# A change to a kernel

A Trainium2 kernel in raw Bass for eight cores. Each change is traced through the code before it is run; then its result is given, and at the end why.

## The inputs

The reference program's inputs, by name, type and shape, before any split over the cores:

~~~text
L0_attn_x: float32 [4, 1024, 128]
L0_attn_Wq: float32 [6, 128, 128]
L0_attn_bq: float32 [6, 128]
L0_attn_Wk: float32 [6, 128, 128]
L0_attn_bk: float32 [6, 128]
L0_attn_Wv: float32 [6, 128, 128]
L0_attn_bv: float32 [6, 128]
L0_attn_Wo: float32 [6, 128, 128]
L0_attn_bo: float32 [6, 128]
L0_attn_omega: float32 [6, 8, 8]
L0_attn_g1: float32 [6, 128]
L0_attn_be1: float32 [6, 128]
L0_attn_W1: float32 [6, 128, 512]
L0_attn_bf1: float32 [6, 512]
L0_attn_W2: float32 [6, 512, 128]
L0_attn_bf2: float32 [6, 128]
L0_attn_g2: float32 [6, 128]
L0_attn_be2: float32 [6, 128]
L0_ffn_qweights: int32 [6, 128, 128]
L0_ffn_scales: float32 [6, 128, 8]
L0_ffn_biases: float32 [6, 128]
L0_ffn_lora_a: float32 [6, 32, 128]
L0_ffn_lora_b: float32 [6, 128, 32]
L0_ffn_ln_gamma: float32 [3, 128]
L0_ffn_ln_beta: float32 [3, 128]
~~~

## The kernel

This version passes the check below. Parts that the changes do not touch are left out, as marked.

~~~python
import concourse.bass as bass
from concourse import mybir
from contextlib import ExitStack
F32 = mybir.dt.float32
F32R = mybir.dt.float32r
I32 = mybir.dt.int32
ACT = mybir.ActivationFunctionType
ALU = mybir.AluOpType
CORES = 8
LAYERS, HEADS, D, FF, DH, M2 = 6, 16, 128, 512, 8, 8
SEQUENCES, LENGTH = 4, 1024
CH = 128
HALF = CH // 2
CPT = 2
TOK = CPT * CH
NBLK = LENGTH // TOK
OWN = NBLK // 2
TASKS = LAYERS * NBLK
PREFIX = range(TASKS - NBLK, TASKS - OWN)
HT_ = HEADS // 2
SLOT = 16
DEN = 8
FT = FF // 128
QBLK = 3
NW = 2 * QBLK
# ... lines 26 to 29 left out
S_X = float(DH) ** -0.25
# ... lines 31 to 33 left out
ITERATIONS = range(-1, TASKS)
STEADY = [("LK", 0, (1,)), ("VP", 0, (3,)), ("XD", 3, (6,)), ("T", 1, (7,)), ("W1b", 2, (4,)), ("SC0", 0, (0, 1, 2, 3)),
# ... lines 36 to 44 left out
START_BANK, TABLES_BANK = 2, 5
# ... lines 46 to 57 left out
def prior(t, back=1):
# ... lines 59 to 66 left out
def count_fills():
    found, held_before, n, held = {}, {}, {}, {}
    order = [(step, it - lag) for it in ITERATIONS for step, lag, _ in STEADY if runs(step, it - lag)]
# ... lines 70 to 80 left out
NORMS = [("in", p) for p in range(NBLK)] + [
    (what, p) for what in ("attn", "x1", *(f"q{k}" for k in range(QBLK)), "h") for p in range(OWN)]
NORM = {what: n for n, what in enumerate(NORMS)}
CENTRED = {NORM[what, p]: n + 1 for n, (what, p) in enumerate((w, p) for w, p in NORMS if w in ("attn", "h"))}
# ... lines 85 to 102 stand in the diff
    def sem(name):
        return ctx.enter_context(nc.semaphore(name))
    with ctx:
        XI = sb("x_in_tok", [128, NBLK, CPT, D])
# ... lines 107 to 133 stand in the diff
        QB = sb("q_bias_row", [1, NW, D])
        QBS = sb("q_bias_sum", [1, D])
        QBC = sb("q_bias_first_two", [128, 1])
        GATE = sb("prefix_gate", [128, 1])
        IDN = sb("identity", [128, 128])
# ... lines 139 to 141 left out
        PARM = sb("head_parity", [128, 2])
        PB = sb("other_head_bias", [128, 2])
        NHALF = sb("minus_half", [128, CPT])
        OMR = sb("omega_rows", [DH, LAYERS, M2])
# ... lines 146 to 181 left out
        NMV = sb("norm_mean_var", [128, NBUF, CPT, 2])
        NVE = sb("norm_var_eps", [128, NBUF, CPT])
# ... lines 184 to 193 stand in the diff
        P = ctx.enter_context(nc.psum_tensor("banks", [128, 8, 512], F32))
        def rows(table, l):
            return table[:, l, :].unsqueeze(1).to_broadcast([128, CPT, D])
        def half(step, t, i=0):
            return P[:, banks_of(step, t)[0], TOK * i:TOK * i + TOK]
        def chunks(step, t):
            return half(step, t).rearrange("p (s e) -> p s e", s=CPT)
        def whole(step, t):
            return P[:, banks_of(step, t)[0], :]
        def attn_bank(s):
            return P[:, ATTN_BANK + s, 0:TOK].rearrange("p (f i) -> p f i", f=2)
        def by_chunk(ap):
# ... lines 206 to 213 stand in the diff
            return P[0:32, 1 + w // 4, D * (w % 4):D * (w % 4) + D]
        def weight_bank(w):
            return P[:, 3 if w < 4 else 1, D * (w % 4):D * (w % 4) + D]
        def q_half(what, p):
            bank, i = what
            return P[:, 4 * p + bank, TOK * i:TOK * i + TOK]
# ... lines 220 to 239 stand in the diff
        wf_hi = sem("w_1_hi_ready"); wf_lo = sem("w_1_lo_ready")
        dq_step = sem("dequantised"); lb_full = sem("lora_b_full"); lb_ready = sem("lora_b_ready")
# ... lines 242 to 252 left out
        kv_masked = sem("chunk_state_ready"); state_0 = sem("state_first_ready"); state_1 = sem("state_second_ready")
# ... lines 254 to 261 left out
        hf_ready = [sem(f"h_feat_ready_{p}") for p in range(OWN)]
        l1_full = [sem(f"first_product_full_{p}") for p in range(OWN)]
# ... lines 264 to 271 stand in the diff
            wait(eng, drained[banks_of(step, t)[0]], FILL[step, t])
        def claim(eng, step, t, which=slice(None)):
            for bank, held in list(zip(banks_of(step, t), HELD_BEFORE[step, t]))[which]:
                if held is not None and held[0] in ("SC0", "SC1"):
                    eng.wait_ge(scores_masked, 4 * nth(held[1]) - (3 if held[0] == "SC0" else 1) + bank // 2)
                elif held is not None and held[0] == "AV":
                    eng.wait_ge(o_copied, nth(held[1]))
                elif held is not None:
                    emptied(eng, *held)
        def attended(eng, t):
            if full_task(t):
                eng.wait_ge(av_done, nth(t))
        def column(name, n):
            return COL[:, COLUMNS[name] + n:COLUMNS[name] + n + 1]
        def v_pair(buf, s, t, g):
            heads = VP[:, buf, s, HT_ * t:HT_ * t + HT_, :].rearrange("p (a b) (q c) -> p a (b q) c", b=2, c=SLOT)
            return heads[:, g, 0::3, :]
# ... lines 289 to 352 stand in the diff
                    ins.then_inc(filled[banks_of(step, t)[0]], 1)
                def keep_warm(n, bank=WARM_BANK):
                    for _ in range(n):
                        nc.tensor.matmul(P[:, bank, 0:CH], IDN[:, :], IDN[:, :], start=True, stop=True)
                def scores(t, f):
# ... lines 358 to 361 left out
                    first, second = slice(0, HALF), slice(HALF, CH)
# ... lines 363 to 379 left out
                def attend(t):
# ... lines 381 to 384 left out
                    pe.wait_ge(state_0, t + 1)
# ... lines 386 to 396 left out
                    for f in range(2):
                        for par in range(2):
                            for s in range(CPT):
                                at = 0 if s else 2 * CH
# ... lines 401 to 418 left out
                def key_values(t):
                    claim(pe, "KV", t)
                    emptied(pe, "KT", t)
                    if t == 0:
                        pe.wait_ge(consts, ALL_CONSTS)
                        pe.wait_ge(col_ready, 1)
# ... lines 425 to 461 left out
                def attention_by_token(t):
                    claim(pe, "T", t)
                    pe.wait_ge(o_copied, nth(t))
                    for s in range(CPT):
                        for f in range(2):
                            at = CH * (2 * s + f)
                            ins = nc.tensor.transpose(whole("T", t)[:, at:at + CH], OS[:, s, f, :], IDN[:, :])
                    fill("T", t, ins)
                def keys_by_token(t):
                    claim(pe, "KT", t)
                    emptied(pe, "LK", t)
                    for s in range(CPT):
                        for f in range(2):
                            at = CH * (2 * s + f)
                            ins = nc.tensor.transpose(whole("KT", t)[:, at:at + CH], PK[:, t % 2, f, CH * s:CH * s + CH],
                                                      IDN[:, :])
                    fill("KT", t, ins)
                def attention_by_feature(t):
                    emptied(pe, "T", t)
# ... lines 481 to 487 stand in the diff
                    transposes(t, "HT", N1[:, t % 2])
                def first_product(t, step, tiles):
# ... lines 490 to 493 left out
                    for i, f in enumerate(tiles):
                        for n, (w, h) in enumerate(((WFH, HFH), (WFH, HFL), (WFL, HFH))):
                            ins = nc.tensor.matmul(half(step, t, i), w[:, l % 2, 128 * f:128 * f + 128], h[:, buf, :],
                                                   start=(n == 0), stop=(n == 2))
                    fill(step, t, ins)
# ... lines 499 to 505 stand in the diff
                        for f in range(FT):
                            ins = nc.tensor.matmul(chunks("W2", t)[:, s, :], Y[:, t % 2, f, CH * s:CH * s + CH],
                                                   WD[:, l, f, :], start=(f == 0), stop=(f == FT - 1))
                    fill("W2", t, ins)
                def x_by_feature(t):
# ... lines 511 to 513 left out
                    else:
# ... lines 515 to 521 stand in the diff
                    pe.wait_ge(om_in, 16)
                    pe.wait_ge(rep_ready, 1)
# ... lines 524 to 533 stand in the diff
                        logits(it, "LK", 1)
                        values(it)
                    if feeds(it - 3):
# ... lines 537 to 542 stand in the diff
                        first_product(it - 2, "W1b", (2, 3))
# ... lines 544 to 565 left out
                    if full_task(it - 1):
# ... lines 567 to 576 stand in the diff
                def lora_weights(first, last):
                    pe.wait_ge(dq_step, 2)
                    pe.wait_ge(lb_ready, 1)
                    for w in range(first, last):
                        nc.tensor.matmul(weight_bank(w), QW[:, w, :], IDN[:, :], start=True, stop=False)
# ... lines 582 to 601 left out
                def add_row(what, row, p):
                    first = what[1] == 0 or what == SUM
# ... lines 604 to 641 left out
                def end():
# ... lines 643 to 657 left out
                    pe.wait_ge(qb_in, 16)
# ... lines 659 to 699 left out
                    for p in range(OWN):
                        add_second(QBLK - 1, p)
                pe.wait_ge(consts, IDENTITY)
                keep_warm(WARM_UP)
                for it in ITERATIONS:
                    layers(it)
# ... lines 706 to 718 stand in the diff
                def lines_squares(t, step, n):
                    full(act, step, t)
                    if n == 0:
                        if prior(t) is not None:
                            full(act, "LQ", prior(t))
                    elif t > 0:
                        full(act, "LK", t - 1)
                    if t == 0:
                        act.wait_ge(bias_done, 1)
# ... lines 728 to 754 left out
                def keys_by_token(t):
# ... lines 756 to 759 left out
                    if t == 0:
                        act.wait_ge(gate_in, 16)
                    drain("KT", t, nc.scalar.activation(KTK[:, t % 2].rearrange("p s f i -> p (s f i)"), whole("KT", t),
                                                        ACT.Identity, scale=scale))
                def attn_copy(t):
# ... lines 765 to 767 left out
                    nc.scalar.activation(OS[:, :].rearrange("p s f i -> p s (f i)"), P[:, ATTN_BANK:ATTN_BANK + CPT, 0:TOK],
                                         ACT.Copy).then_inc(o_copied, 1)
                def attention_features(t):
# ... lines 771 to 773 left out
                    drain("AT", t, nc.scalar.activation(by_chunk(AF[:, :]), chunks("AT", t), ACT.Copy))
                def x_features(t):
                    full(act, "XD", t)
                    to, hi = by_chunk(XT[:, t % NBLK, :]), by_chunk(XH[:, t % 2, :])
                    if t in INPUTS:
                        nc.scalar.activation(hi, chunks("XD", t), ACT.Copy)
                        drain("XD", t, nc.scalar.activation(to, chunks("XD", t), ACT.Copy))
# ... lines 781 to 791 left out
                def hidden_layer(t, step, tiles):
                    full(act, step, t)
                    if prior(t, 2) is not None:
                        full(act, "W2", prior(t, 2))
                    for i, f in enumerate(tiles):
# ... lines 797 to 805 stand in the diff
                        ins = nc.scalar.activation(LBT[:, w[0]:w[-1] + 1, :].rearrange("p w d -> p (w d)"),
                                                   P[0:32, 1 + n, 0:D * len(w)], ACT.Copy)
                    ins.then_inc(lb_ready, 1)
                def lora_weights(n):
                    w = range(0, 4) if n == 0 else range(4, NW)
                    act.wait_ge(we_full, n + 1)
                    nc.scalar.activation(WE[:, w[0]:w[-1] + 1, :].rearrange("p w d -> p (w d)"),
                                         P[:, 1 if n else 3, 0:D * len(w)], ACT.Copy).then_inc(we_ready, 1)
                def second_weight_rows():
                    act.wait_ge(wr_full, 1)
                    nc.scalar.activation(WR[:, :, :].rearrange("p w d -> p (w d)"),
                                         P[:, WEIGHT_ROWS_BANK, 0:D * (QBLK - 1)], ACT.Copy).then_inc(wr_ready, 1)
                def folded_weights():
                    act.wait_ge(wm_full, 1)
                    nc.scalar.activation(WM[:, :, :].rearrange("p w d -> p (w d)"),
                                         P[:, FOLDED_BANK, 0:D * (QBLK - 1)], ACT.Copy).then_inc(wm_ready, 1)
                def layers(it):
# ... lines 823 to 844 left out
                    if full_task(it - 1):
# ... lines 846 to 860 stand in the diff
                def h_by_features(p):
                    act.wait_ge(ht_full[p], 1)
                    nc.scalar.activation(HF[:, 0, p, :], q_half(H_T, p), ACT.Copy).then_inc(hf_ready[p], 1)
# ... lines 864 to 868 left out
                def gelu(k, p):
                    act.wait_ge(gt_full[p], k + 1)
                    nc.scalar.activation(GF[:, k % 2, p, :], q_half(G_T, p), ACT.Gelu, bias=column("ln_b", k),
                                         scale=column("ln_g", k)).then_inc(gelu_done[p], 1)
# ... lines 873 to 899 left out
            def _(dve):
                nc.vector.memset(VP[:, :, :, :, :], 0.0).then_inc(zeroed, 1)
                def statistics(n, src):
                    for s in range(CPT):
                        nc.vector.bn_stats(NST[:, s, :], src[:, s, :]).then_inc(n_stats, 1)
# ... lines 905 to 917 left out
                def omega_by_head():
                    dve.wait_ge(consts, HEAD_ROWS)
                    dve.wait_ge(om_full, 1)
                    nc.vector.tensor_tensor(om[0:64, :, :, 0, :],
                                            omega_bank().unsqueeze(2).to_broadcast([64, LAYERS, HT_, M2]),
                                            HM8[0:64, :].unsqueeze(1).unsqueeze(3).to_broadcast([64, LAYERS, HT_, M2]),
                                            ALU.mult).then_inc(om_step, 1)
                def logit_weights():
# ... lines 926 to 928 left out
                    nc.vector.tensor_scalar(OM[64:128, :, :].rearrange("p l (h c) -> p l h c", h=HT_),
                                            HM8[64:128, :].unsqueeze(1).unsqueeze(3)
                                            .to_broadcast([64, LAYERS, HT_, 2 * M2]),
                                            -0.5, None, ALU.mult).then_inc(om_step, 1)
                def parities():
                    dve.wait_ge(consts, HEAD_BLOCKS)
                    heads = BDM[:, :].rearrange("p (g a c) -> p a g c", a=2, c=SLOT)[:, :, :, 0]
                    nc.vector.tensor_reduce(PARM[:, :], heads, mybir.AxisListType.X, ALU.add).then_inc(par_ready, 1)
# ... lines 937 to 945 stand in the diff
                    attended(dve, t - 2)
                    dve.wait_ge(scores_full, 4 * (nth(t) - 1) + 2 * f + pair + 1)
                    banks = slice(2 * pair, 2 * pair + 2)
                    nc.vector.tensor_tensor(SM[:, t % 2, f, banks, :], P[:, banks, 0:3 * CH],
                                            MASK[:, :, :].rearrange("p a i -> p (a i)").unsqueeze(1)
                                            .to_broadcast([128, 2, 3 * CH]), ALU.mult).then_inc(scores_masked, 1)
                def divide(t):
# ... lines 953 to 955 left out
                    nc.vector.tensor_scalar(DN[:, 0, :], o[:, :, DEN], DEN_EPS, None, ALU.add).then_inc(den_step, 1)
# ... lines 957 to 961 left out
                    nc.vector.tensor_tensor(AK[:, :, :].rearrange("p s (h d) -> p (s h) d", d=DH), o[:, :, 0:DH],
                                            DN[:, 1, :].unsqueeze(2).to_broadcast([128, CPT * HEADS, DH]),
                                            ALU.mult).then_inc(drained[banks_of("T", t)[0]], 1)
                def statistics_1(t):
# ... lines 966 to 972 left out
                    nc.vector.tensor_scalar(VE1[:, buf, :], MV1[:, buf, :, 1], LN_EPS, None, ALU.add).then_inc(var_1, 1)
                def statistics_2(t):
# ... lines 975 to 981 left out
                    nc.vector.tensor_scalar(VE2[:, buf, :], MV2[:, buf, :, 1], LN_EPS, None, ALU.add).then_inc(var_2, 1)
# ... lines 983 to 1000 left out
                def add_state(t):
                    full(dve, "KV", t)
                    buf = t % 2
                    own = PARM[:, :].unsqueeze(1).unsqueeze(3).to_broadcast([128, 2 * CPT, 2, SLOT])
# ... lines 1005 to 1010 left out
                    if t % NBLK == 0:
                        nc.vector.tensor_copy(SF[:, buf, 0], KVM[:, 0]).then_inc(state_0, 1)
                    else:
                        nc.vector.tensor_tensor(SF[:, buf, 0], SF[:, 1 - buf, 1], KVM[:, 0], ALU.add).then_inc(state_0, 1)
                    dve.wait_ge(state_0, t + 1)
                    attended(dve, t - 1)
# ... lines 1017 to 1023 stand in the diff
                    if t >= 2:
                        full(dve, "KV", t - 2)
                    for s in range(CPT):
# ... lines 1027 to 1033 stand in the diff
                    dve.wait_ge(xk_ready, fed(t - NBLK))
                    nc.vector.tensor_tensor(R1[:, t % 2], chunks("WO", t), XK[:, t % NBLK], ALU.add) \
                        .then_inc(drained[banks_of("WO", t)[0]], 1)
                    emptied(dve, "WO", t)
                    statistics_1(t)
                def feed_forward_sum(t):
                    full(dve, "W2", t)
                    dve.wait_ge(h1b_ready, nth(t))
                    nc.vector.tensor_tensor(R2[:, t % 2], chunks("W2", t), H1B[:, t % 2], ALU.add) \
                        .then_inc(drained[banks_of("W2", t)[0]], 1)
                    emptied(dve, "W2", t)
                    statistics_2(t)
                def h1_lo(t):
                    emptied(dve, "HT", t)
                    nc.vector.tensor_tensor(HFL[:, t % 2, :], HF1[:, :], HFH[:, t % 2, :].bitcast(F32), ALU.subtract) \
                        .then_inc(hf_lo, 1)
                def input_normalised(p):
                    dve.wait_ge(x_in[p], 32)
# ... lines 1052 to 1058 stand in the diff
                    v = QW[:, :, :].rearrange("p w (g c) -> p w g c", c=16)
                    nc.vector.tensor_tensor(v, v, QSC[:, :, :].unsqueeze(3).to_broadcast([128, NW, 8, 16]), ALU.mult) \
                        .then_inc(dq_step, 1)
                def layers(it):
# ... lines 1063 to 1086 left out
                    if it == O1 - 1:
                        second_biases()
# ... lines 1089 to 1095 stand in the diff
                    ins.then_inc(gain_out, 1)
                def output_bias(p):
                    t = TASKS - OWN + p
# ... lines 1099 to 1123 left out
                def input_statistics(p):
                    dve.wait_ge(n_out, NORM["attn", p] + 1)
# ... lines 1126 to 1133 left out
                def second_biases():
                    nc.vector.tensor_tensor(QBC[:, :], column("qb", 1), column("qb", 3), ALU.add).then_inc(qbc_ready, 1)
                    dve.wait_ge(qb_in, 16)
                    nc.vector.tensor_tensor(QBS[:, :], QB[:, 1, :], QB[:, 3, :], ALU.add).then_inc(qbs_step, 1)
                    dve.wait_ge(qbs_step, 1)
                    nc.vector.tensor_tensor(QBS[:, :], QBS[:, :], QB[:, 5, :], ALU.add).then_inc(qbs_ready, 1)
# ... lines 1140 to 1177 left out
                        output(p)
                dve.wait_ge(consts, IDENTITY)
# ... lines 1180 to 1186 stand in the diff
                other_head_bias()
                for it in ITERATIONS:
                    layers(it)
                end()
            @block.gpsimd
            def _(pool):
                def select(t, op, pattern, base, mult, fill, n):
                    pool.wait_ge(consts, n)
                    pool.affine_select(out=t, in_=t, compare_op=op, fill=fill, base=base, pattern=pattern,
                                       channel_multiplier=mult).then_inc(consts, 1)
# ... lines 1197 to 1200 left out
                def weights_qk_lo(l):
                    pool.wait_ge(wq_hi, l + 1)
                    nc.gpsimd.tensor_tensor(WQL[:, l % 2, :], WQK[:, l, :], WQH[:, l % 2, :].bitcast(F32), ALU.subtract) \
                        .then_inc(wq_lo, 1)
                def weights_1_lo(l):
                    pool.wait_ge(wf_hi, l + 1)
                    nc.gpsimd.tensor_tensor(WFL[:, l % 2, :], WF[:, l, :], WFH[:, l % 2, :].bitcast(F32), ALU.subtract) \
                        .then_inc(wf_lo, 1)
# ... lines 1209 to 1211 left out
                def layer_rstd_2(t):
                    pool.wait_ge(var_2, nth(t))
# ... lines 1214 to 1220 stand in the diff
                    pool.wait_ge(norm_2, n)
                    own = XK[:, t % NBLK]
                    nc.gpsimd.tensor_tensor(own, N2[:, t % 2], rows(G2, l), ALU.mult).then_inc(gain_2, 1)
                    pool.wait_ge(gain_2, n)
                    nc.gpsimd.tensor_tensor(own, own, rows(BE2, l), ALU.add).then_inc(xk_ready, 1)
# ... lines 1226 to 1229 left out
                def h1_tokens(t):
# ... lines 1231 to 1234 left out
                    nc.gpsimd.tensor_tensor(H1B[:, buf], N1[:, buf], rows(G1, l), ALU.mult).then_inc(gain_1, 1)
                    pool.wait_ge(gain_1, n)
                    nc.gpsimd.tensor_tensor(H1B[:, buf], H1B[:, buf], rows(BE1, l), ALU.add).then_inc(h1b_ready, 1)
                def layers(it):
# ... lines 1239 to 1252 left out
                    if it == 0:
                        weights_1_lo(0)
                        h1_table(0)
                    elif it > 0 and (it + 1) % NBLK == 0 and l < LAYERS:
# ... lines 1257 to 1267 stand in the diff
                    h1_tokens(O1)
                    rstd(NORM["attn", 0])
                    layer_rstd_2(O1)
# ... lines 1271 to 1281 stand in the diff
                pool.memset(NHALF[:, :], -0.5).then_inc(consts, 1)
                select(IDN[:, :], ALU.not_equal, [[-1, 128]], 0, 1, 1.0, 2)
# ... lines 1284 to 1304 left out
                            pool.memset(VP[:, buf, s, par::2, SLOT * par + DEN], 1.0).then_inc(consts, 1)
# ... lines 1306 to 1331 stand in the diff
~~~

## The check

Each version is built for the chip and then run in the instruction-level simulator with its race detector on. The run must end, and the outputs must be finite and agree with the reference within bounds. A version can fail by a data race, a semaphore race, a deadlock, NaN or inf, wrong values, a read of memory that it has not written, or a refusal by the build. The simulator fills memory that was never written with NaN and refuses most reads of bytes that still belong to an earlier tile. The race detector takes semaphore waits and drains, with what follows from them, as order. Queue order serves between TensorE's matmuls and transposes, except in the row-tile case below; on another engine it does not order a compute instruction's write after an earlier compute instruction's read, whatever the distance. It also counts as data races, when nothing orders them, two engines on one PSUM bank and 32-partition quadrant, reads included; two matmuls from different row tiles of one tiling mode into one bank and quadrant; and two Pool instructions in which different Q7 cores both read or both write the same 16 partitions, the cores being counted from each operand's start partition. A wait on an engine's compute instruction covers its earlier compute instructions. Most reads of SBUF or PSUM bytes last written under another tensor's name are refused, padding included.

## Change 1, to the kernel above

~~~diff
--- before.py
+++ after.py
@@ -85,18 +85,18 @@
 NBUF = 4
 COLUMNS, at = {}, 0
 for name, n in (("g1", LAYERS), ("be1", LAYERS), ("g2", LAYERS), ("be2", LAYERS), ("bf1", LAYERS * FT),
-                ("ln_g", QBLK), ("ln_b", QBLK), ("qb", NW)):
+                ("ln_g", QBLK), ("ln_b", QBLK), ("qb", NW), ("bq", LAYERS), ("bk", LAYERS)):
     COLUMNS[name] = at
     at += n
 NCOL = at
 IDENTITY, HEAD_ROWS, HEAD_BLOCKS, CAUSAL = 3, 8, 12, 14
 ALL_CONSTS = CAUSAL + 2 * CPT * 2
-ROWS_HERE = 16 * 6
+ROWS = ("bv", "bv", "bo", "g1", "be1", "bf2", "g2", "be2")
+EARLY_ROWS = 3
 def wait(eng, sem, value):
     if value > 0:
         eng.wait_ge(sem, value)
-def sandwich(nc, gate, x, Wq, bq, Wk, bk, Wv, bv, Wo, bo, omega, g1, be1, W1, bf1, W2, bf2, g2, be2,
-             qw, qscale, qbias, lora_a, lora_b, ln_g, ln_b, out):
+def sandwich(nc, gate, x, w_attn, w_ffn, layer_rows, tables, omega, q_int, q_scales_b, lora_a, q_bias, out):
     ctx = ExitStack()
     def sb(name, shape, dt=F32):
         return ctx.enter_context(nc.sbuf_tensor(name, shape, dt))
@@ -107,27 +107,17 @@
         XK = sb("x_tok", [128, NBLK, CPT, D])
         XT = sb("x_feat", [128, NBLK, TOK])
         X1 = sb("x1_tok", [128, OWN, CPT, D])
-        WQK = sb("w_qk", [128, LAYERS, 2 * D])
+        WA = sb("w_attn", [128, LAYERS, 4 * D])
         WQH = sb("w_qk_hi", [128, 2, 2 * D], F32R)
         WQL = sb("w_qk_lo", [128, 2, 2 * D], F32R)
         OM = sb("w_logits", [128, LAYERS, D])
         TABLES = sb("tables_by_row", [NCOL, D])
         COL = sb("tables_by_feature", [128, NCOL])
-        BQKR = sb("b_qk_by_row", [2 * LAYERS, D])
         BQK = sb("b_qk", [128, 2 * LAYERS])
-        WV = sb("w_v", [128, LAYERS, D])
-        WO = sb("w_o", [128, LAYERS, D])
-        WF = sb("w_1", [128, LAYERS, FF])
+        WFD = sb("w_ffn", [128, LAYERS, 2, FF])
         WFH = sb("w_1_hi", [128, 2, FF], F32R)
         WFL = sb("w_1_lo", [128, 2, FF], F32R)
-        WD = sb("w_2", [128, LAYERS, FT, D])
-        BV = sb("bv_rows", [128, LAYERS, D])
-        BO = sb("bo_rows", [128, LAYERS, D])
-        G1 = sb("g1_rows", [128, LAYERS, D])
-        BE1 = sb("be1_rows", [128, LAYERS, D])
-        BF2 = sb("bf2_rows", [128, LAYERS, D])
-        G2 = sb("g2_rows", [128, LAYERS, D])
-        BE2 = sb("be2_rows", [128, LAYERS, D])
+        LROWS = sb("layer_rows", [128, LAYERS, len(ROWS), D])
         WE = sb("w_eff", [128, NW, D])
         WR = sb("w_eff_rows", [128, QBLK - 1, D])
         WM = sb("w_eff_folded", [128, QBLK - 1, D])
@@ -184,10 +174,16 @@
         NRS = sb("norm_rstd", [128, NBUF, CPT])
         QI = sb("q_int", [128, NW, D], I32)
         QW = sb("q_weights", [128, NW, D])
-        QSC = sb("q_scales", [128, NW, 8])
+        QSB = sb("q_scales_lora_b", [128, NW * (8 + 32)])
         LA = sb("lora_a", [32, NW, D])
-        LB = sb("lora_b", [128, NW, 32])
         LBT = sb("lora_b_by_rank", [32, NW, D])
+        WQK, WV, WO = WA[:, :, 0:2 * D], WA[:, :, 2 * D:3 * D], WA[:, :, 3 * D:4 * D]
+        WF = WFD[:, :, 0, :]
+        WD = WFD[:, :, 1, :].rearrange("p l (t d) -> p l t d", t=FT)
+        BV = LROWS[:, :, 0:CPT, :]
+        BO, G1, BE1, BF2, G2, BE2 = (LROWS[:, :, ROWS.index(name), :] for name in ("bo", "g1", "be1", "bf2", "g2", "be2"))
+        QSC = QSB[:, 0:NW * 8].rearrange("p (w g) -> p w g", w=NW)
+        LB = QSB[:, NW * 8:NW * (8 + 32)].rearrange("p (w r) -> p w r", w=NW)
         HF = XN[:, :, :, :].rearrange("p (b q) s f -> p b q (s f)", q=OWN)
         RQ, NQ = KTK[:, 0], KTK[:, 1]
         GF = QS[:, :, :].rearrange("p (b q) i -> p b q i", q=OWN)
@@ -206,8 +202,6 @@
             return ap.rearrange("p (s e) -> p s e", s=CPT)
         def omega_bank():
             return P[0:HT_ * DH, START_BANK, 0:LAYERS * M2].rearrange("p (l m) -> p l m", l=LAYERS)
-        def bias_bank():
-            return P[:, START_BANK, HALF:HALF + 2 * LAYERS]
         def tables_bank():
             return P[:, TABLES_BANK, 0:NCOL]
         def rank_bank(w):
@@ -220,20 +214,18 @@
         H_T, SUM, G_T = (0, 0), (0, 1), (2, 0)
         L_1 = [((1, 3)[k % 2], k // 2) for k in range(QBLK)]
         x_in = [sem(f"x_in_{p}") for p in range(NBLK)]
-        om_in = sem("omega_in"); tables_in = sem("tables_in"); bqk_in = sem("b_qk_in"); gate_in = sem("gate_in")
-        wqk_in = [sem(f"w_qk_in_{n}") for n in ("first", "rest")]
-        wv_in = [sem(f"w_v_in_{n}") for n in ("first", "rest")]
-        wo_in = [sem(f"w_o_in_{n}") for n in ("first", "rest")]
-        wf_in = [sem(f"w_1_in_{n}") for n in ("first", "rest")]
-        wd_in = [sem(f"w_2_in_{n}") for n in ("first", "rest")]
-        bv_in = [sem(f"bv_rows_in_{n}") for n in ("first", "rest")]
-        bo_in = sem("bo_row_in_first"); rows_in = [sem(f"rows_in_{n}") for n in ("first", "rest")]
+        om_in = sem("omega_in"); tables_in = sem("tables_in"); gate_in = sem("gate_in")
+        qk_in = [sem(f"w_attn_in_{l}") for l in range(LAYERS)]
+        vo_in = [sem("w_vo_in_first")] + qk_in[1:]
+        ffn_in = [sem(f"w_ffn_in_{l}") for l in range(LAYERS)]
+        rows_in = [sem(f"rows_in_{l}") for l in range(LAYERS)]
+        bvo_in = [sem("bv_bo_rows_in_first")] + rows_in[1:]
         q_in = sem("q_in"); qb_in = sem("q_bias_in")
         stored = sem("stored")
         consts = sem("consts"); par_ready = sem("head_parity_ready"); zeroed = sem("values_zeroed")
         pb_ready = sem("other_head_bias_ready")
         rep_ready = sem("repeat_rows_ready"); om_full = sem("omega_repeated"); om_step = sem("logit_weights_step")
-        bqk_full = sem("b_qk_by_feature"); bias_done = sem("b_qk_scaled")
+        bias_done = sem("b_qk_scaled")
         tables_t = sem("tables_transposed"); col_ready = sem("tables_ready")
         bo_added = sem("be2_bo_ready"); bf2_added = sem("be1_bf2_ready")
         wq_hi = sem("w_qk_hi_ready"); wq_lo = sem("w_qk_lo_ready")
@@ -264,8 +256,8 @@
         gt_full = [sem(f"normed_feat_full_{p}") for p in range(OWN)]
         gelu_done = [sem(f"gelu_ready_{p}") for p in range(OWN)]
         sum_full = [sem(f"sum_full_{p}") for p in range(OWN)]
-        def weights_here(eng, arrived, l, parts=1):
-            eng.wait_ge(arrived[min(l, 1)], 16 * parts)
+        def weights_here(eng, arrived, l):
+            eng.wait_ge(arrived[l], 16)
         def full(eng, step, t):
             wait(eng, filled[banks_of(step, t)[0]], FILL[step, t])
         def emptied(eng, step, t):
@@ -289,64 +281,34 @@
         with nc.Block() as block:
             @block.sync
             def _(sp):
-                quarters = x.rearrange("(p q i) f -> p i q f", q=2 * CPT, i=HALF)
-                out_quarters = out.rearrange("(p q i) f -> p i q f", q=2 * CPT, i=HALF)
                 def tokens(p):
-                    sp.dma_start(XI[0:HALF, p], quarters[p, :, 0::3]).then_inc(x_in[p], 16)
-                    sp.dma_start(XI[HALF:CH, p], quarters[p, :, 1:3]).then_inc(x_in[p], 16)
-                def weights(dst, src, arrived, l):
-                    layers = slice(0, 1) if l == 0 else slice(1, LAYERS)
-                    sp.dma_start(dst[:, layers], src[layers].rearrange("l d e -> d l e")).then_inc(arrived[l], 16)
-                def second_weights(l):
-                    layers = slice(0, 1) if l == 0 else slice(1, LAYERS)
-                    for f in range(FT):
-                        sp.dma_start(WD[:, layers, f, :], W2[layers, 128 * f:128 * f + 128, :]
-                                     .rearrange("l f d -> f l d")).then_inc(wd_in[l], 16)
-                def row(dst, src, arrived, l):
-                    layers = slice(0, 1) if l == 0 else slice(1, LAYERS)
-                    sp.dma_start(dst[:, layers], src[layers].partition_broadcast(128)).then_inc(arrived, 16)
+                    sp.dma_start(XI[:, p], x[p]).then_inc(x_in[p], 16)
+                def after_state(t):
+                    sp.wait_ge(state_0, t + 1)
                 tokens(0)
-                weights(WQK[:, :, 0:D], Wq, wqk_in, 0)
-                weights(WQK[:, :, D:2 * D], Wk, wqk_in, 0)
-                for n, src in enumerate((bq, bk)):
-                    sp.dma_start(BQKR[LAYERS * n:LAYERS * n + LAYERS, :], src).then_inc(bqk_in, 16)
+                sp.dma_start(WA[:, 0, 0:2 * D], w_attn[0, :, 0:2 * D]).then_inc(qk_in[0], 16)
                 tokens(1)
-                weights(WV, Wv, wv_in, 0)
-                row(BV, bv, bv_in[0], 0)
                 for p in range(2, NBLK):
                     tokens(p)
-                for table, src in (("g1", g1), ("be1", be1), ("g2", g2), ("be2", be2),
-                                   ("bf1", bf1.rearrange("l (t f) -> (l t) f", t=FT)), ("ln_g", ln_g), ("ln_b", ln_b),
-                                   ("qb", qbias)):
-                    at = COLUMNS[table]
-                    sp.dma_start(TABLES[at:at + src.shape[0], :], src).then_inc(tables_in, 16)
-                row(BO, bo, bo_in, 0)
-                weights(WO, Wo, wo_in, 0)
-                weights(WF, W1, wf_in, 0)
-                for table, src in ((G1, g1), (BE1, be1), (BF2, bf2)):
-                    row(table, src, rows_in[0], 0)
-                second_weights(0)
-                for table, src in ((G2, g2), (BE2, be2)):
-                    row(table, src, rows_in[0], 0)
-                for table, src in ((BO, bo), (G1, g1), (BE1, be1), (BF2, bf2), (G2, g2), (BE2, be2)):
-                    row(table, src, rows_in[1], 1)
-                row(BV, bv, bv_in[1], 1)
-                weights(WQK[:, :, 0:D], Wq, wqk_in, 1)
-                weights(WQK[:, :, D:2 * D], Wk, wqk_in, 1)
-                weights(WV, Wv, wv_in, 1)
-                weights(WO, Wo, wo_in, 1)
-                weights(WF, W1, wf_in, 1)
-                second_weights(1)
-                sp.dma_start(QI[:, :, :], qw.rearrange("w o d -> o w d")).then_inc(q_in, 16)
-                sp.dma_start(QSC[:, :, :], qscale.rearrange("w o g -> o w g")).then_inc(q_in, 16)
-                sp.dma_start(LA[:, :, :], lora_a.rearrange("w r d -> r w d")).then_inc(q_in, 16)
-                sp.dma_start(LB[:, :, :], lora_b.rearrange("w o r -> o w r")).then_inc(q_in, 16)
-                sp.dma_start(QB[:, :, :], qbias.unsqueeze(0)).then_inc(qb_in, 16)
+                sp.dma_start(LROWS[:, 0, EARLY_ROWS:], layer_rows[0, EARLY_ROWS:].partition_broadcast(128)) \
+                    .then_inc(rows_in[0], 16)
+                sp.dma_start(WFD[:, 0], w_ffn[0]).then_inc(ffn_in[0], 16)
+                for l in range(1, LAYERS):
+                    after_state(NBLK * l - 4)
+                    sp.dma_start(WA[:, l], w_attn[l]).then_inc(qk_in[l], 16)
+                    after_state(NBLK * l - 3)
+                    sp.dma_start(LROWS[:, l], layer_rows[l].partition_broadcast(128)).then_inc(rows_in[l], 16)
+                    after_state(NBLK * l - 2)
+                    sp.dma_start(WFD[:, l], w_ffn[l]).then_inc(ffn_in[l], 16)
+                after_state(TASKS - 5)
+                sp.dma_start(QI[:, :, :], q_int).then_inc(q_in, 16)
+                sp.dma_start(QSB[:, :], q_scales_b).then_inc(q_in, 16)
+                sp.dma_start(LA[:, :, :], lora_a).then_inc(q_in, 16)
+                sp.dma_start(QB[:, :, :], q_bias).then_inc(qb_in, 16)
                 for p in range(OWN):
                     sp.wait_ge(n_out, NORM["h", p] + 1)
-                    sp.dma_start(out_quarters[p, :, 0::3], XK[0:HALF, OWN + p]).then_inc(stored, 16)
-                    sp.dma_start(out_quarters[p, :, 1:3], XK[HALF:CH, OWN + p]).then_inc(stored, 16)
-                sp.wait_ge(stored, 2 * 16 * OWN)
+                    sp.dma_start(out[p], XK[:, OWN + p]).then_inc(stored, 16)
+                sp.wait_ge(stored, 16 * OWN)
             @block.tensor
             def _(pe):
                 def fill(step, t, ins):
@@ -481,7 +443,7 @@
                     transposes(t, "AT", AK)
                 def out_projection(t):
                     emptied(pe, "AT", t)
-                    weights_here(pe, wo_in, t // NBLK)
+                    weights_here(pe, vo_in, t // NBLK)
                     by_token(t, "WO", AF, WO[:, t // NBLK, :])
                 def h1_by_feature(t):
                     pe.wait_ge(norm_1, nth(t))
@@ -499,7 +461,7 @@
                 def second_product(t):
                     l = t // NBLK
                     claim(pe, "W2", t)
-                    weights_here(pe, wd_in, l, FT)
+                    weights_here(pe, ffn_in, l)
                     emptied(pe, "W1a", t)
                     emptied(pe, "W1b", t)
                     for s in range(CPT):
@@ -515,7 +477,7 @@
                         pe.wait_ge(norm_2, nth(t))
                         transposes(t, "XD", N2[:, t % 2])
                 def values(t):
-                    weights_here(pe, wv_in, t // NBLK)
+                    weights_here(pe, vo_in, t // NBLK)
                     emptied(pe, "XD", t - NBLK)
                     by_token(t, "VP", XT[:, t % NBLK], WV[:, t // NBLK, :])
                 def logit_tables():
@@ -524,10 +486,8 @@
                     nc.tensor.matmul(omega_bank().rearrange("p l m -> p (l m)"),
                                      REP[:, :, :].rearrange("p h d -> p (h d)"),
                                      OMR[:, :, :].rearrange("p l m -> p (l m)"), start=True, stop=True).then_inc(om_full, 1)
-                    pe.wait_ge(bqk_in, 16 * 2)
-                    nc.tensor.transpose(bias_bank(), BQKR[:, :], IDN[0:2 * LAYERS, 0:2 * LAYERS]).then_inc(bqk_full, 1)
                 def feature_tables():
-                    pe.wait_ge(tables_in, 16 * 8)
+                    pe.wait_ge(tables_in, 16)
                     nc.tensor.transpose(tables_bank(), TABLES[:, :], IDN[0:NCOL, 0:NCOL]).then_inc(tables_t, 1)
                 def layers(it):
                     if any_task(it):
@@ -537,6 +497,7 @@
                         x_by_feature(it - 3)
                     if it == -1:
                         logit_tables()
+                        feature_tables()
                     if full_task(it - 1):
                         attention_by_token(it - 1)
                     if full_task(it - 2):
@@ -567,10 +528,8 @@
                         h1_by_feature(it - 1)
                     if full_task(it):
                         attend(it)
-                    if it == -1:
-                        feature_tables()
                 def lora_b_by_rank():
-                    pe.wait_ge(q_in, 64)
+                    pe.wait_ge(q_in, 48)
                     for w in range(NW):
                         ins = nc.tensor.transpose(rank_bank(w), LB[:, w, :], IDN[:, :])
                     ins.then_inc(lb_full, 1)
@@ -706,13 +665,17 @@
                 end()
             @block.scalar
             def _(act):
-                act.dma_start(OMR[:, :, :], omega.rearrange("l d m -> d l m")).then_inc(om_in, 16)
+                act.dma_start(OMR[:, :, :], omega).then_inc(om_in, 16)
+                act.dma_start(TABLES[:, :], tables).then_inc(tables_in, 16)
+                act.dma_start(WA[:, 0, 2 * D:], w_attn[0, :, 2 * D:]).then_inc(vo_in[0], 16)
+                act.dma_start(LROWS[:, 0, 0:EARLY_ROWS], layer_rows[0, 0:EARLY_ROWS].partition_broadcast(128)) \
+                    .then_inc(bvo_in[0], 16)
                 act.dma_start(GATE[:, :], gate).then_inc(gate_in, 16)
                 def weights_qk(l):
-                    weights_here(act, wqk_in, l, 2)
+                    weights_here(act, qk_in, l)
                     nc.scalar.activation(WQH[:, l % 2, :], WQK[:, l, :], ACT.Copy).then_inc(wq_hi, 1)
                 def weights_1(l):
-                    weights_here(act, wf_in, l)
+                    weights_here(act, ffn_in, l)
                     nc.scalar.activation(WFH[:, l % 2, :], WF[:, l, :], ACT.Copy).then_inc(wf_hi, 1)
                 def drain(step, t, ins):
                     ins.then_inc(drained[banks_of(step, t)[0]], 1)
@@ -797,9 +760,6 @@
                         ins = nc.scalar.activation(Y[:, t % 2, f, :], half(step, t, i), ACT.Relu,
                                                    bias=column("bf1", t // NBLK * FT + f))
                     drain(step, t, ins)
-                def feature_tables():
-                    act.wait_ge(tables_t, 1)
-                    nc.scalar.activation(COL[:, :], tables_bank(), ACT.Copy).then_inc(col_ready, 1)
                 def lora_b_by_rank():
                     act.wait_ge(lb_full, 1)
                     for n, w in enumerate((range(0, 4), range(4, NW))):
@@ -846,15 +806,13 @@
                         h1_features(it - 1)
                     if full_task(it + 1):
                         phi_q(it + 1)
-                    if it == -1:
-                        feature_tables()
                     if it == 0:
                         weights_1(0)
-                    l = (it + 1) // NBLK + 1
+                    l = it // NBLK + 1
                     if it >= 0 and l < LAYERS:
-                        if (it + 1) % NBLK == 2:
+                        if it % NBLK == 2:
                             weights_qk(l)
-                        if (it + 1) % NBLK == 3:
+                        if it % NBLK == 3:
                             weights_1(l)
                     if it == O1:
                         nc.scalar.activation(GELU[:, :], COL[:, 0:1], ACT.Gelu)
@@ -937,9 +895,11 @@
                 def other_head_bias():
                     dve.wait_ge(par_ready, 1)
                     nc.vector.tensor_scalar(PB[:, :], PARM[:, :], -1.0, -OTHER_HEAD, ALU.add, ALU.mult).then_inc(pb_ready, 1)
-                def scaled_biases():
-                    dve.wait_ge(bqk_full, 1)
-                    nc.vector.tensor_scalar(BQK[:, :], bias_bank(), S_X, None, ALU.mult).then_inc(bias_done, 1)
+                def feature_tables():
+                    dve.wait_ge(tables_t, 1)
+                    nc.vector.tensor_scalar(BQK[:, :], tables_bank()[:, COLUMNS["bq"]:], S_X, None, ALU.mult) \
+                        .then_inc(bias_done, 1)
+                    nc.vector.tensor_copy(COL[:, :], tables_bank()).then_inc(col_ready, 1)
                 def mask(t, f, pair):
                     if t == 0:
                         dve.wait_ge(consts, CAUSAL)
@@ -1017,7 +977,7 @@
                     nc.vector.tensor_tensor(SF[:, buf, 1], SF[:, buf, 0], KVM[:, 1], ALU.add).then_inc(state_1, 1)
                 def values(t):
                     full(dve, "VP", t)
-                    dve.wait_ge(bv_in[min(t // NBLK, 1)], 16)
+                    dve.wait_ge(bvo_in[t // NBLK], 16)
                     if t == 0:
                         dve.wait_ge(zeroed, 1)
                     attended(dve, t - 2)
@@ -1027,7 +987,7 @@
                         dst = VP[:, t % 2, s].rearrange("p (a b) (q c) -> p a (b q) c", b=2, c=SLOT)
                         ins = nc.vector.tensor_tensor(
                             dst[:, :, 0::3, 0:DH], chunks("VP", t)[:, s, :].rearrange("p (a b d) -> p a b d", b=2, d=DH),
-                            BV[:, t // NBLK, :].rearrange("p (a b d) -> p a b d", b=2, d=DH), ALU.add)
+                            BV[:, t // NBLK, s, :].rearrange("p (a b d) -> p a b d", b=2, d=DH), ALU.add)
                     ins.then_inc(drained[banks_of("VP", t)[0]], 1)
                 def attention_sum(t):
                     full(dve, "WO", t)
@@ -1052,7 +1012,7 @@
                     statistics(NORM["in", p], XI[:, p])
                     normalise(NORM["in", p], XN[:, p], XI[:, p])
                 def dequantise():
-                    dve.wait_ge(q_in, 64)
+                    dve.wait_ge(q_in, 48)
                     nc.vector.tensor_scalar(QW[:, :, :], QI[:, :, :], 1.0 / 7.5, -1.0, ALU.mult, ALU.add) \
                         .then_inc(dq_step, 1)
                     dve.wait_ge(dq_step, 1)
@@ -1089,7 +1049,7 @@
                         dequantise()
                 def output_gain(p):
                     t = TASKS - OWN + p
-                    dve.wait_ge(rows_in[1], ROWS_HERE)
+                    dve.wait_ge(rows_in[LAYERS - 1], 16)
                     for s in range(CPT):
                         ins = nc.vector.scalar_tensor_tensor(RQ[:, p, s, :], R2[:, t % 2, s, :], MV2[:, t % 2, s, 0:1],
                                                              G2[:, LAYERS - 1, :], ALU.subtract, ALU.mult)
@@ -1180,7 +1140,7 @@
                 nc.vector.tensor_copy(REP[:, :, :], IDN[0:DH, 0:DH].unsqueeze(1).to_broadcast([DH, HT_, DH])) \
                     .then_inc(rep_ready, 1)
                 input_normalised(0)
-                scaled_biases()
+                feature_tables()
                 omega_by_head()
                 logit_weights()
                 parities()
@@ -1214,7 +1174,7 @@
                     nc.gpsimd.tensor_tensor(RS2[:, t % 2, :], VE2[:, t % 2, :], NHALF[:, :], ALU.pow).then_inc(rstd_2, 1)
                 def input_tokens(p):
                     pool.wait_ge(n_out, NORM["in", p] + 1)
-                    pool.wait_ge(bo_in, 16)
+                    pool.wait_ge(bvo_in[0], 16)
                     nc.gpsimd.tensor_tensor(XK[:, p], XN[:, p], rows(BO, 0), ALU.add).then_inc(xk_ready, 1)
                 def x_tokens(t):
                     l, n = t // NBLK, nth(t)
@@ -1257,11 +1217,12 @@
                         h1_table(l)
                     if it >= 0 and it % NBLK == 2 and it // NBLK + 1 < LAYERS:
                         x_table(it // NBLK)
-                    if it >= 0 and l + 1 < LAYERS:
-                        if (it + 1) % NBLK == 2:
-                            weights_qk_lo(l + 1)
-                        if (it + 1) % NBLK == 3:
-                            weights_1_lo(l + 1)
+                    after = it // NBLK + 1
+                    if it >= 0 and after < LAYERS:
+                        if it % NBLK == 2:
+                            weights_qk_lo(after)
+                        if it % NBLK == 3:
+                            weights_1_lo(after)
                 def end():
                     layer_rstd_1(O1)
                     layer_rstd_2(O0)
@@ -1271,11 +1232,12 @@
                     for n in range(NORM["attn", 1], len(NORMS)):
                         rstd(n)
                 def h1_table(l):
-                    pool.wait_ge(rows_in[min(l, 1)], 16 * (5 if l == 0 else 6))
+                    pool.wait_ge(rows_in[l], 16)
                     nc.gpsimd.tensor_tensor(BE1[:, l, :], BE1[:, l, :], BF2[:, l, :], ALU.add).then_inc(bf2_added, 1)
                     pool.wait_ge(bf2_added, l + 1)
                 def x_table(l):
-                    pool.wait_ge(rows_in[1], ROWS_HERE)
+                    pool.wait_ge(bvo_in[l + 1], 16)
+                    pool.wait_ge(rows_in[l], 16)
                     nc.gpsimd.tensor_tensor(BE2[:, l, :], BE2[:, l, :], BO[:, l + 1, :], ALU.add).then_inc(bo_added, 1)
                     pool.wait_ge(bo_added, l + 1)
                 pool.memset(IDN[:, :], 0.0).then_inc(consts, 1)
@@ -1306,26 +1268,45 @@
                 for it in ITERATIONS:
                     layers(it)
                 end()
-SHARED = ["Wq", "bq", "Wk", "bk", "Wv", "bv", "Wo", "bo", "omega", "g1", "be1", "W1", "bf1", "W2", "bf2", "g2", "be2"]
-NAMES = [f"L0_attn_{n}" for n in SHARED] + [f"L0_ffn_{n}" for n in
-         ("qweights", "scales", "biases", "lora_a", "lora_b", "ln_gamma", "ln_beta")]
+def laid_out(inputs):
+    import numpy as np
+    attn = {name[len("L0_attn_"):]: np.asarray(a) for name, a in inputs.items() if name.startswith("L0_attn_")}
+    ffn = {name[len("L0_ffn_"):]: np.asarray(a) for name, a in inputs.items() if name.startswith("L0_ffn_")}
+    by_column = {"bf1": attn["bf1"].reshape(LAYERS * FT, D), "ln_g": ffn["ln_gamma"], "ln_b": ffn["ln_beta"],
+                 "qb": ffn["biases"]}
+    turned = {name: ffn[name].transpose(1, 0, 2).reshape(ffn[name].shape[1], -1) for name in
+              ("qweights", "scales", "lora_a", "lora_b")}
+    packed = {
+        "w_attn": np.concatenate([attn[name] for name in ("Wq", "Wk", "Wv", "Wo")], 2),
+        "w_ffn": np.stack([attn["W1"], attn["W2"].reshape(LAYERS, FT, 128, D).transpose(0, 2, 1, 3).reshape(LAYERS, 128, FF)], 2),
+        "layer_rows": np.stack([attn[name] for name in ROWS], 1),
+        "tables": np.concatenate([by_column[name] if name in by_column else attn[name] for name in COLUMNS]),
+        "omega": attn["omega"].transpose(1, 0, 2),
+        "q_int": turned["qweights"],
+        "q_scales_b": np.concatenate([turned["scales"], turned["lora_b"]], 1),
+        "lora_a": turned["lora_a"],
+        "q_bias": ffn["biases"].reshape(1, NW, D),
+    }
+    return {f"packed_{name}": np.ascontiguousarray(a) for name, a in packed.items()}
 def kernel(**inputs):
     import numpy as np
     import concourse.bacc as bacc
     from concourse.bass_utils import run_bass_kernel_spmd
     x = np.asarray(inputs["L0_attn_x"])
     own = LENGTH // 2
-    shared = {name: np.ascontiguousarray(inputs[name]) for name in NAMES}
+    shared = laid_out(inputs)
+    order = np.arange(LENGTH).reshape(NBLK, 2 * CPT, HALF)[:, [[0, 3], [1, 2]]].transpose(0, 1, 3, 2).reshape(NBLK, CH, CPT)
     maps = []
     for core in range(CORES):
         seq, late = divmod(core, 2)
         tokens = x[seq] if late else np.concatenate([x[seq, :own], x[seq, :own]])
-        maps.append({"x": np.ascontiguousarray(tokens), "gate": np.full((128, 1), late, np.float32), **shared})
+        maps.append({"x": np.ascontiguousarray(tokens[order].reshape(NBLK, CH, CPT * D)), "gate": np.full((128, 1), late, np.float32), **shared})
     nc = bacc.Bacc("TRN2", target_bir_lowering=False, num_devices=1)
     args = [nc.dram_tensor(name, maps[0][name].shape, mybir.dt.from_np(maps[0][name].dtype), kind="ExternalInput").ap()
-            for name in ["gate", "x"] + NAMES]
-    out = nc.dram_tensor("out", (own, D), F32, kind="ExternalOutput").ap()
+            for name in ["gate", "x", *shared]]
+    out = nc.dram_tensor("out", (OWN, CH, CPT * D), F32, kind="ExternalOutput").ap()
     sandwich(nc, *args, out)
     res = run_bass_kernel_spmd(nc, maps, core_ids=list(range(CORES)))
-    halves = [res.results[core]["out"] for core in range(CORES)]
+    back = np.argsort(order[:OWN].reshape(-1))
+    halves = [res.results[core]["out"].reshape(own, D)[back] for core in range(CORES)]
     return np.stack([np.concatenate(halves[2 * s:2 * s + 2]) for s in range(SEQUENCES)])
~~~

### Trace

1. Hunks in the diff's order.
   - Constants: COLUMNS gains bq and bk; ROWS and EARLY_ROWS replace ROWS_HERE; the signature takes packed inputs.
   - Buffers: WA, WFD, LROWS and QSB replace separate tensors, with views; BQKR goes.
   - PSUM: bias_bank goes.
   - Semaphores: qk_in, vo_in, ffn_in, rows_in and bvo_in are per layer; bqk_in and bqk_full go; weights_here waits 16.
   - sync: one DMA per transfer, per-layer loads gated on state_0, whole-tile stores.
   - tensor: the arrival waits change; feature_tables moves behind logit_tables.
   - scalar: five early DMAs; feature_tables goes; the split of weights moves one iteration.
   - vector: feature_tables writes BQK and COL; BV is indexed by s; q_in is waited at 48.
   - gpsimd: row waits and the timing of the low parts.
   - host: laid_out, token order and output reordering.

2. Columns. The old sum is 6+6+6+6+24+3+3+6 = 60, with LAYERS 6, FT 4, QBLK 3 and NW 6. With bq and bk, NCOL is 72. TABLES is [72, 128], the transpose uses `IDN[0:NCOL, 0:NCOL]`, and `tables_bank()[:, COLUMNS["bq"]:]` gives columns 60 to 71, which is 12, the width of BQK. The old BQKR had bq in rows 0 to 5 and bk in rows 6 to 11; the order is kept. Host concatenation goes through COLUMNS in the same order, bf1 reshaped to 24 rows.

3. Bank 5 and COL. PE writes bank 5 and increments tables_t; DVE waits `tables_t, 1`, reads twice, and increments bias_done and then col_ready. Could PE refill bank 5 under the DVE reads? key_values at t = 0 holds `pe.wait_ge(col_ready, 1)`, and that wait covers both DVE reads. The banks of steps whose table entries are left out are not shown. ACT now reads a COL that DVE wrote: hidden_layer reads it after `full(act, step, t)`, whose PE producer stands behind the col_ready wait. BQK keeps `act.wait_ge(bias_done, 1)`.

4. Could the move of feature_tables make a cycle? DVE runs input_normalised(0), then waits tables_t, then does omega_by_head. PE at it = -1 runs logit_tables and feature_tables back to back, before later logits that need the omega weights. rep_ready precedes DVE's wait, so PE gets there. The new order has no cycle of its own, provided input_normalised(0) ends.

5. Does input_normalised(0) end? The function begins `dve.wait_ge(x_in[p], 32)`. That line is printed in the kernel just before the part that stands in the diff; the hunk starts at old line 1052 with `statistics(NORM["in", p], XI[:, p])`, so the wait is line 1051 and unchanged. Before, tokens(p) issued two DMAs, each `.then_inc(x_in[p], 16)`, total 32. Now tokens(p) is one line: `sp.dma_start(XI[:, p], x[p]).then_inc(x_in[p], 16)`.

6. Could x_in[0] still get to 32? tokens is called as tokens(0), tokens(1), and tokens(2), tokens(3) in `range(2, NBLK)`, with NBLK = 1024/256 = 4. Each p is loaded once. The semaphores are distinct, `x_in = [sem(f"x_in_{p}") ...]`. No other printed line increments x_in; the scalar engine's DMAs use om_in, tables_in, vo_in, bvo_in and gate_in. The Trainium skill's DMA page states that a copy raises its semaphore to the full 16 when all its data has landed, and a completion increment of 16 gives no more than that. So x_in[0] ends at 16, and the wait for 32 is never met.

7. What stands behind it. DVE stops before statistics of block 0. tables_t is never awaited, omega_by_head never runs, and n_out for "in", 0 does not come. Pool's input_tokens(0) waits on n_out, PE on the normalised input and omega weights, ACT on PE. SP waits in `after_state(0)` for state_0, written by DVE. Every engine ends in a wait with no producer left.

8. Other counts, to see whether 32 is an isolated remainder. q_in: QI, QSB and LA give 48, and both waits say 48. qb_in: one DMA, wait 16. tables_in: 16. qk_in[l], ffn_in[l], rows_in[l], each one DMA, wait 16. vo_in[1:] and bvo_in[1:] alias qk_in and rows_in, whose one DMA loads the whole layer. stored: two DMAs, wait `16 * OWN` = 32. Only x_in disagrees.

9. Row views. ROWS places bv at 0 and 1, bo at 2, g1 at 3; EARLY_ROWS = 3 loads 0 to 2 on bvo_in[0] and 3 to 7 on rows_in[0]. h1_table needs be1 and bf2, rows 4 and 5, and waits rows_in[l]. x_table needs be2 of l and bo of l+1, and waits for both. BV[:, l, s, :] exists for s = 0, 1 with equal rows.

10. Build. XI[:, p] is [128, 2, 128] and x[p] is [128, 256]; q_int and q_scales_b have similar differences of grouping with equal element counts. Whether the builder takes a DMA whose sides group the free elements differently is not shown, and the Trainium skill does not say; the element counts match row by row. SBUF changes: LROWS adds one row of 6 × 512 = 3072 bytes, BQKR frees 512, so growth is 2560 bytes; the total cannot be formed from the printed lines. Semaphores: 17 go and 20 come, a small rise.

11. Weighing. The unmet wait on x_in[0] is certain on every schedule and stands at the very start of the vector engine's work. A refusal over DMA shapes would be an earlier event, and no line supports it. The forecast is a deadlock: DVE waits for 32 on a semaphore that will stop at 16.

Verdict before the run: it deadlocks (chance of passing: 2 in 100).

### Result

The version deadlocked.

~~~text
DeadlockException: Deadlock detected!
simulate(): machine quiescent with 28 timeline(s) still parked — deadlock:
  core 0 I-111: parked on SemWait { wait: SyncWait { sync_type: semaphore, id: 162, ant_name: Some("norm_out_ready"), wait_mode: sem_ge_imm, wait_value: Some(1), wait_reg: None }, receive_overhead_ns: 29 }
  core 0 I-5434: parked on SemWait { wait: SyncWait { sync_type: semaphore, id: 171, ant_name: Some("bank6_filled"), wait_mode: sem_ge_imm, wait_value: Some(1), wait_reg: None }, receive_overhead_ns: 8 }
  core 0 I-60: parked on SemWait { wait: SyncWait { sync_type: semaphore, id: 187, ant_name: Some("state_first_ready"), wait_mode: sem_ge_imm, wait_value: Some(1), wait_reg: None }, receive_overhead_ns: 0 }
  core 0 I-6584: parked on SemWait { wait: SyncWait { sync_type: semaphore, id: 100, ant_name: Some("x_in_0"), wait_mode: sem_ge_imm, wait_value: Some(32), wait_reg: None }, receive_overhead_ns: 7 }
[cut]
~~~

## Trying a fix

Steps 5 and 6 found this fault: the message's `x_in_0`, parked at `wait_value: Some(32)`, is the wait in `input_normalised`, while the single DMA in `tokens(p)` gives 16. The waits on `norm_out_ready`, `bank6_filled` and `state_first_ready` follow from it. The wait has to ask for 16.

~~~diff
--- before.py
+++ after.py
@@ -1009,5 +1009,5 @@
                         .then_inc(hf_lo, 1)
                 def input_normalised(p):
-                    dve.wait_ge(x_in[p], 32)
+                    dve.wait_ge(x_in[p], 16)
                     statistics(NORM["in", p], XI[:, p])
                     normalise(NORM["in", p], XN[:, p], XI[:, p])
~~~

With 16 the wait counts exactly the one DMA that fills `XI[:, p]`, so all four blocks can be normalised and the chain behind them starts. The other arrival counts already match their DMAs. What remains is risk that the deadlock hid: the new load gates and the shifted weight splits against left-out lines. The build got past the DMA shapes, since the simulator ran. A pass is more likely than not. Chance of passing: 77 in 100.

The patched version passed the check.

The run confirms that the wait at 32 was the only fault the check met (the patched version was not run on a chip). The patch cures it: 16 is the full count of the one load, so no order is added or lost, and the change is kept whole. Splitting the load in `tokens(p)` in two again would also meet 32, but would take back part of the change.

## Why change 1 failed

A wait on a semaphore can ask for no more than the increments that reach it give. The rule comes from the code's own counts. Before the change, the two DMAs per block in `tokens(p)` gave 16 + 16, exactly what the vector engine awaited.

A chip would hang too (not run): the skill's hang page lists unsatisfiable semaphore waits as a cause.

The trace in hindsight. The forecast was right, and steps 5 and 6 decided it.

Step 10 has two false statements. "q_int and q_scales_b have similar differences of grouping" is wrong for the second: `QSB` has 6 × (8 + 32) = 240 columns and the packed array has 48 + 192 = 240, both two-dimensional. "growth is 2560 bytes" omits `COL`, which gains 12 × 4 = 48, making 2608 per partition among the printed tensors.

Step 7's account of the tensor and scalar engines rests partly on left-out lines. The first run already settles that the build takes `XI[:, p]` from `x[p]`; the patched version's pass settles that the new bank 5 and row waits satisfy the check.

To carry over. When several DMAs that increment one semaphore are merged into one, recount the total against every wait on it, including waits in lines the diff leaves untouched.
